# A change to a kernel

A Trainium2 kernel in Tile for eight cores. Each change is traced through the code before it is run; then its result is given, and at the end why.

## The inputs

From the reference program:

~~~python
kernel_name = 'mk_conv_preact_d2_conv_nchw32_r2_93db34'
~~~

The reference program's inputs, by name, type and shape, before any split over the cores:

~~~text
x: bfloat16 [8, 32, 256, 256]
L0_conv_finsler_params: bfloat16 [32, 6]
L1_conv_proj_w: bfloat16 [32, 32, 1, 1]
L1_conv_proj_b: bfloat16 [32]
L1_conv_dw_w: bfloat16 [32, 1, 3, 3]
L1_conv_dw_b: bfloat16 [32]
L1_conv_bn_g: bfloat16 [32]
L1_conv_bn_b: bfloat16 [32]
L1_conv_off_w: bfloat16 [2, 32, 1, 1]
~~~

## The kernel

This version passes the check below.

~~~python
import contextlib
import numpy as np
import ml_dtypes
import concourse.bass as bass
import concourse.tile as tile
from concourse import mybir
from concourse.kernels.custom_comms.operand import get_peer_info
from concourse.libnrt import PhysicalAddress, logical_to_physical_core_id
BF = mybir.dt.bfloat16
F32 = mybir.dt.float32
I32 = mybir.dt.int32
AF = mybir.ActivationFunctionType
ALU = mybir.AluOpType
AX = mybir.AxisListType
PW = 266
UW = 26 * PW + 16
YW = 258
GROUPS = [list(range(8))]
NEG = -1e30
def input_shard_spec():
    ch = ("core_a", "core_b", "hbm")
    return {"x": (None, ch, None, None), "L0_conv_finsler_params": (ch, None)}
def _consts():
    co = np.arange(-5, 6, dtype=np.float64)
    yy, xx = np.meshgrid(co, co, indexing="ij")
    rho = np.hypot(yy, xx)
    th = np.arctan2(yy, xx)
    basis = np.stack([np.cos(((k + 1) // 2) * th) if k % 2 else np.sin(((k + 1) // 2) * th) for k in range(1, 7)])
    basis = basis.reshape(6, 121)
    e = 1.3 / 0.3
    nu = 0.3 * 1.3 ** (-e)
    tab = (nu * rho**e).reshape(121)
    tabp = np.full(128, 1e30)
    tabp[:121] = tab
    bp = np.zeros((6, 128))
    bp[:, :121] = basis
    p = np.arange(128)
    avb = (p[:, None] // 16 == p[None, :] // 16) / 32.0
    avg = (p[:, None] // 16 == (p[None, :] % 32) // 4) / (2 * 65536.0)
    gsel = np.stack([(p % 4) // 2 == 0, (p % 4) // 2 == 1], 1).astype(float)
    edge = np.stack([p % 16 == 0, p % 16 == 15], 1).astype(float)
    avo = (p[:, None] % 32 == p[None, :] % 32) / 32.0
    m0 = np.zeros((128, 3, 4))
    me = np.zeros((128, 3, 4))
    for q in range(128):
        for dy in range(3):
            for ro in range(4):
                m0[q, dy, ro] = float(q // 32 - ro == dy - 1)
    me[0:32, 0, 0] = 1
    me[32:64, 2, 3] = 1
    me[64, 0, 0] = 1
    me[96, 2, 3] = 1
    for j in range(4):
        for dy in range(3):
            for ro in range(4):
                me[65 + j, dy, ro] = float(j - ro == dy - 1)
    selr = (p[:, None] // 32 == p[None, :] // 32).astype(float)
    ident = np.eye(128)
    f = np.concatenate([avb, avg, avo, ident, m0.reshape(128, 12), me.reshape(128, 12), selr, gsel, edge, (1 - edge) * 3e38], 1).astype(np.float32)
    return e, bp.astype(np.float32), np.tile(tabp.astype(np.float32), (128, 1)), f
def _route(arm, rank):
    dst = logical_to_physical_core_id(arm.logical - arm.logical % 8 + rank, arm.node_id_4)
    pa = PhysicalAddress.from_phys(dst, node_id=arm.node_id_4)
    peer = get_peer_info(arm.pa, pa)
    return peer.peer_pid, peer.peer_routing_id, peer.peer_dma_mask
def kernel(tc, ins, outs):
    nc = tc.nc
    core = nc.partition_id()
    x, fp = ins["x"], ins["L0_conv_finsler_params"]
    out = outs[0]
    e_exp, bp_np, tab_np, cf_np = _consts()
    bp_d = nc.inline_tensor(bp_np, "cbasis")
    tab_d = nc.inline_tensor(tab_np, "ctab")
    cf_d = nc.inline_tensor(cf_np, "cmats")
    eye_d = nc.inline_tensor(np.concatenate([np.eye(128), -np.eye(128)], 1).astype(ml_dtypes.bfloat16), "ceye")
    idx_d = nc.inline_tensor(np.tile(np.arange(128, dtype=np.float32), (4, 1)), "cidx")
    ind = np.zeros((6, 64, YW), np.float32)
    ind[:, :, 1:257] = 1
    ind[0, 0] = 0
    ind[5, 63] = 0
    ind_d = nc.inline_tensor(ind.reshape(6, 64 * YW).astype(ml_dtypes.bfloat16), "cind")
    ydr = [nc.dram_tensor(f"ydr{i}", (8, 16, 4096), BF) for i in range(4)]
    NCH = 16
    NS = 3
    QC = 64 // NCH
    stg = [nc.dram_tensor(f"stg{k}", (32, QC, 4, 256), BF) for k in range(NCH)]
    xap = x[:, :, :, :]
    def xsrc(off, dims):
        return bass.AP(xap.tensor, xap.offset + off, dims)
    with tc.sbuf_pool(name="c", bufs=1) as cp, tc.sbuf_pool(name="A", bufs=1) as A, contextlib.ExitStack() as es:
        cf = cp.tile([128, cf_np.shape[1]], F32, name="cf")
        avb, avg, avo, ident = (cf[:, 128 * j : 128 * (j + 1)] for j in range(4))
        m0 = cf[:, 512:524]
        me = cf[:, 524:536]
        selr = cf[:, 536:664]
        gsel = cf[:, 664:666]
        edge, inner = cf[:, 666:668], cf[:, 668:670]
        tab = cp.tile([128, 128], F32, name="tab")
        bt = cp.tile([6, 128], F32, name="bt")
        idxf = cp.tile([4, 128], F32, name="idxf")
        fpb = cp.tile([6, 4], BF, name="fpb")
        fpT = cp.tile([6, 4], F32, name="fpT")
        fpx = cp.tile([6, 4, 128], F32, name="fpx")
        kneg = cp.tile([128, 4, 128], F32, name="kneg")
        lst = cp.tile([4, 264], I32, name="lst")
        q0 = cp.tile([1, 4, 128], F32, name="q0")
        eye = cp.tile([128, 256], BF, name="eye")
        W0 = cp.tile([128, 3, 128], BF, name="W0")
        WE = cp.tile([128, 3, 128], BF, name="WE")
        B0 = cp.tile([128, 3, 128], F32, name="B0")
        BE = cp.tile([128, 3, 128], F32, name="BE")
        bnp = cp.tile([128, 4], F32, name="bnp")
        offw = cp.tile([128, 2, 128], BF, name="offw")
        Y0 = A.tile([128, 64, YW], BF, name="Y0")
        svr = cp.tile([128, 4], F32, name="svr")
        ball = cp.tile([128, 8, 2], F32, name="ball")
        L0 = es.enter_context(tc.sbuf_pool(name="L0", bufs=1))
        BIG = L0.tile([128, 3 * UW], BF, name="BIG")
        X3 = L0.tile([128, 7168], BF, name="X3")
        cc = es.enter_context(
            tc.collective(
                replica_groups=GROUPS,
                shared_outs=[d[:, :, :] for d in ydr] + [BIG[:], X3[:], svr[:], ball[:]],
                sems=6 + 8 * NS,
            )
        )
        v = nc.vector
        with tc.psum_pool(name="ps0", bufs=1) as ps0:
            X = [BIG[:, i * UW : (i + 1) * UW] for i in range(3)] + [X3[:, 0:UW]]
            E = BIG[:, 0 : 64 * YW].rearrange("p (q c) -> p q c", c=YW)
            WORK = L0.tile([128, 4 * 4096], BF, name="WORK")
            WORK2 = L0.tile([128, 4 * 4096 + 64], BF, name="WORK2")
            wk = [W[:, 4096 * j : 4096 * j + 4096].rearrange("p (r c) -> p r c", c=256) for W in (WORK, WORK2) for j in range(4)]
            acc, y, ev, rl, vt, va, vp = wk[0:2], wk[2], wk[3], wk[4], wk[5], wk[6], wk[7]
            jk = va
            VP2 = L0.tile([128, 4096], BF, name="VP2")
            vp2 = VP2[:].rearrange("p (r c) -> p r c", c=256)
            nc.scalar.dma_start(fpb[:], fp[:, :].rearrange("c k -> k c"), allow_slow_non_contiguous=True)
            nc.scalar.dma_start(bt[:], bp_d[:, :])
            nc.scalar.dma_start(tab[:], tab_d[:, :])
            nc.scalar.dma_start(idxf[:], idx_d[:, :])
            nc.scalar.dma_start(cf[:], cf_d[:, :])
            nc.scalar.dma_start(eye[:], eye_d[:, :])
            v.memset(X[0][0:1, 0 : 5 * PW], 0.0)
            for i in range(4):
                xr = X[i][:, 0 : 26 * PW].rearrange("p (r c) -> p r c", c=PW)
                for b in range(8):
                    base = (b * 4 + i) * 65536
                    lo, hi = (1, 16) if i + b == 0 else (0, 15) if (i, b) == (3, 7) else (0, 16)
                    nc.sync.dma_start(
                        xr[b * 16 + lo : b * 16 + hi, :, 5:261], xsrc(base + (16 * lo - 5) * 256, [[4096, hi - lo], [256, 26], [1, 256]])
                    )
                    if i + b == 0:
                        nc.sync.dma_start(xr[0:1, 5:26, 5:261], xsrc(0, [[4096, 1], [256, 21], [1, 256]]))
                    if (i, b) == (3, 7):
                        nc.sync.dma_start(xr[127:128, 0:21, 5:261], xsrc(base + 235 * 256, [[4096, 1], [256, 21], [1, 256]]))
                        nc.sync.dma_start(xr[127:128, 21:26, 5:261], xsrc(base, [[4096, 1], [256, 5], [1, 256]]))
            xv = [X[i][:, 0 : 26 * PW].rearrange("p (r c) -> p r c", c=PW) for i in range(4)]
            v.tensor_copy(fpT[:], fpb[:])
            v.tensor_copy(fpx[:], fpT[:].unsqueeze(2).to_broadcast([6, 4, 128]))
            pk = ps0.tile([4, 128], F32, name="pk")
            pkb = ps0.tile([128, 4, 128], F32, name="pkb")
            kk = L0.tile([4, 128], F32, name="kk")
            nc.tensor.matmul(pk[:], lhsT=fpT[:], rhs=bt[:], start=True, stop=True)
            for i in range(4):
                nc.tensor.matmul(pkb[:, i, :], lhsT=fpx[:, i, :], rhs=bt[:], start=True, stop=True)
            nc.scalar.activation(kk[:], pk[:], AF.Exp, scale=-e_exp)
            nc.scalar.activation(kneg[:], pkb[:], AF.Exp, scale=-e_exp)
            v.tensor_tensor(kk[:], kk[:], tab[0:4, :], op=ALU.mult)
            v.tensor_tensor(kneg[:], kneg[:], tab[:].unsqueeze(1).to_broadcast([128, 4, 128]), op=ALU.mult)
            v.tensor_scalar(kk[:], kk[:], 1000.0, 16.0, op0=ALU.min, op1=ALU.mult)
            v.tensor_scalar(kk[:], kk[:], 1.0, 0.0, op0=ALU.subtract, op1=ALU.max)
            ki = L0.tile([4, 128], I32, name="ki")
            kf = L0.tile([4, 128], F32, name="kf")
            ks = L0.tile([4, 128], F32, name="ks")
            v.tensor_copy(ki[:], kk[:])
            v.tensor_copy(kf[:], ki[:])
            v.scalar_tensor_tensor(kf[:], kf[:], -128.0, idxf[:], op0=ALU.mult, op1=ALU.subtract)
            v.memset(kf[:, 60:61], 1.0)
            for j in range(16):
                v.max(ks[:, 8 * j : 8 * j + 8], kf[:])
                v.match_replace(kf[:], ks[:, 8 * j : 8 * j + 8], kf[:], -1e9)
            v.tensor_scalar(kf[:, 0:8], ks[:, 1:9], -1.0, None, op0=ALU.mult)
            v.memset(kf[:, 8:9], 60.0)
            v.tensor_scalar(kf[:, 9:128], ks[:, 9:128], -1.0, None, op0=ALU.mult)
            v.tensor_copy(ki[:], kf[:])
            qi = L0.tile([4, 128], I32, name="qi")
            qf = L0.tile([4, 128], F32, name="qf")
            v.tensor_scalar(qi[:], ki[:], 7, None, op0=ALU.logical_shift_right)
            v.tensor_copy(qf[:], qi[:])
            v.tensor_scalar(qf[:], qf[:], 1 / 16.01, -0.001, op0=ALU.mult, op1=ALU.add)
            nc.gpsimd.dma_start(q0[:], qf[:])
            v.tensor_scalar(ki[:], ki[:], 127, None, op0=ALU.bitwise_and)
            v.memset(ki[:, 121:128], 60)
            l2 = lst[:, 0:256].rearrange("p (n two) -> p n two", two=2)
            v.tensor_copy(l2[:, :, 1], ki[:])
            v.tensor_scalar(qi[:], ki[:], 745, None, op0=ALU.mult)
            v.tensor_scalar(qi[:], qi[:], 13, None, op0=ALU.logical_shift_right)
            v.tensor_scalar(qi[:], qi[:], 255, None, op0=ALU.mult)
            v.tensor_tensor(l2[:, :, 0], qi[:], ki[:], op=ALU.add)
            st = L0.tile([128, 4, 8, 6], F32, name="st")
            ag = L0.tile([128, 4, 2], F32, name="ag")
            me2 = L0.tile([128, 2, 2], F32, name="me2")
            gs = L0.tile([128, 2, 4], F32, name="gs")
            pst = ps0.tile([128, 2], F32, name="pst")
            pb32 = L0.tile([128, 2], F32, name="pb32")
            caps = L0.tile([128, 4], F32, name="caps")
            def moments(gp):
                i, j = 2 * gp, 2 * gp + 1
                for s in range(8):
                    v.bn_stats(st[:, i, s, :], xv[i][:, 5 + 2 * s : 7 + 2 * s, 5:261])
                nc.scalar.activation(jk, xv[j][:, 5:21, 5:261], AF.Identity, accum_out=ag[:, j, 0:1])
                nc.scalar.activation(jk, xv[j][:, 5:21, 5:261], AF.Square, accum_out=ag[:, j, 1:2])
                v.bn_aggr(ag[:, i, :], st[:, i, :, :])
                sq = L0.tile([128, 2], F32, name=f"sq{gp}")
                v.tensor_scalar(ag[:, j, :], ag[:, j, :], 1 / 4096.0, None, op0=ALU.mult)
                v.tensor_tensor(sq[:, 0:1], ag[:, i, 0:1], ag[:, i, 0:1], op=ALU.mult)
                v.tensor_tensor(sq[:, 0:1], sq[:, 0:1], ag[:, i, 1:2], op=ALU.add)
                v.tensor_tensor(me2[:, gp, 0:1], ag[:, i, 0:1], ag[:, j, 0:1], op=ALU.add)
                v.tensor_tensor(me2[:, gp, 1:2], sq[:, 0:1], ag[:, j, 1:2], op=ALU.add)
            def group_stats(gp, ps):
                i, j = 2 * gp, 2 * gp + 1
                sq = L0.tile([128, 2], F32, name=f"sv{gp}")
                nc.tensor.matmul(ps, lhsT=avb, rhs=me2[:, gp, :], start=True, stop=True, skip_group_check=True)
                v.tensor_copy(gs[:, gp, 0:2], ps)
                v.tensor_tensor(sq[:, 0:1], gs[:, gp, 0:1], gs[:, gp, 0:1], op=ALU.mult)
                v.tensor_tensor(sq[:, 0:1], gs[:, gp, 1:2], sq[:, 0:1], op=ALU.subtract)
                v.tensor_scalar(sq[:, 0:1], sq[:, 0:1], 0.0, 1e-5, op0=ALU.max, op1=ALU.add)
                nc.scalar.sqrt(gs[:, gp, 1:2], sq[:, 0:1])
                v.reciprocal(gs[:, gp, 2:3], gs[:, gp, 1:2])
                v.scalar_tensor_tensor(gs[:, gp, 3:4], gs[:, gp, 0:1], -1.0, gs[:, gp, 2:3], op0=ALU.mult, op1=ALU.mult)
                pad = L0.tile([128, 1], F32, name=f"pad{gp}")
                v.scalar_tensor_tensor(pad[:], gs[:, gp, 1:2], -364.0, gs[:, gp, 0:1], op0=ALU.mult, op1=ALU.add)
                pb = L0.tile([128, 1], BF, name=f"pb{gp}")
                v.tensor_copy(pb[:], pad[:])
                v.tensor_copy(pb32[:, gp : gp + 1], pb[:])
                top, bot = caps[:, 2 * gp : 2 * gp + 1], caps[:, 2 * gp + 1 : 2 * gp + 2]
                v.tensor_tensor(caps[:, 2 * gp : 2 * gp + 2], edge, pb32[:, gp : gp + 1].to_broadcast([128, 2]), op=ALU.mult)
                v.tensor_tensor(caps[:, 2 * gp : 2 * gp + 2], caps[:, 2 * gp : 2 * gp + 2], inner, op=ALU.add)
                for c in (i, j):
                    t = X[c]
                    xr = xv[c]
                    v.tensor_copy(xr[:, :, 0:5], pb[:].unsqueeze(2).to_broadcast([128, 26, 5]))
                    v.tensor_copy(xr[:, :, 261:266], pb[:].unsqueeze(2).to_broadcast([128, 26, 5]))
                    v.tensor_copy(t[:, 26 * PW : UW], pb[:].to_broadcast([128, 16]))
                    for rows, cap in ((slice(0, 5), top), (slice(21, 26), bot)):
                        v.tensor_scalar(xr[:, rows, 5:261], xr[:, rows, 5:261], cap, pb32[:, gp : gp + 1], op0=ALU.min, op1=ALU.max)
                v.tensor_scalar(
                    kneg[:, i : i + 2, :], kneg[:, i : i + 2, :], gs[:, gp, 1:2], -1.0, op0=ALU.mult, op1=ALU.mult
                )
            moments(0)
            group_stats(0, pst[:])
            wp, g = A, nc.gpsimd
            pjb = wp.tile([128, 32], BF, name="pjb")
            pb0 = wp.tile([128, 32], F32, name="pb0")
            pbe = wp.tile([128, 32], F32, name="pbe")
            pbb = wp.tile([128, 32], BF, name="pbb")
            dwb = wp.tile([128, 288], BF, name="dwb")
            dwf = wp.tile([128, 9, 32], F32, name="dwf")
            t9 = wp.tile([128, 9, 32], F32, name="t9")
            owb = wp.tile([128, 2], BF, name="owb")
            owf = wp.tile([128, 2], F32, name="owf")
            bnb = wp.tile([128, 3], BF, name="bnb")
            pw = ins["L1_conv_proj_w"]
            for r in range(4):
                nc.gpsimd.dma_start(owb[32 * r : 32 * r + 32, :], ins["L1_conv_off_w"][:, :, :, :].rearrange("a c u v -> c (a u v)"), allow_slow_non_contiguous=True)
                for j, nm in enumerate(("L1_conv_dw_b", "L1_conv_bn_g", "L1_conv_bn_b")):
                    nc.gpsimd.dma_start(bnb[32 * r : 32 * r + 32, j : j + 1], ins[nm][:].unsqueeze(1))
                nc.gpsimd.dma_start(pjb[32 * r : 32 * r + 32, :], pw[:, :, 0, 0].rearrange("o c -> c o"), allow_slow_non_contiguous=True)
            nc.gpsimd.dma_start(pbb[:], ins["L1_conv_proj_b"][:].partition_broadcast(128))
            nc.gpsimd.dma_start(dwb[:], ins["L1_conv_dw_w"][:, :, :, :].rearrange("o u a b -> (o u a b)").partition_broadcast(128))
            g.tensor_copy(dwf[:], dwb[:].rearrange("p (o t) -> p t o", t=9))
            g.tensor_copy(pb0[:], pjb[:])
            g.tensor_copy(pbe[0:64, :], pjb[0:64, :])
            g.tensor_copy(pbe[64:128, :], pbb[64:128, :])
            g.tensor_copy(owf[:], owb[:])
            g.tensor_copy(bnp[:, 0:3], bnb[:])
            for pbx, mm, BB in ((pb0, m0, B0), (pbe, me, BE)):
                g.tensor_tensor(t9[:], dwf[:], pbx[:].unsqueeze(1).to_broadcast([128, 9, 32]), op=ALU.mult)
                B4 = BB[:].rearrange("p x (r o) -> p x r o", r=4)
                t33 = t9[:].rearrange("p (a b) o -> p a b o", b=3)
                tm = wp.tile([128, 3, 4, 32], F32, name="tm_" + ("a" if BB is B0 else "b"))
                for dy in range(3):
                    g.tensor_tensor(
                        B4 if dy == 0 else tm[:],
                        t33[:, dy].unsqueeze(2).to_broadcast([128, 3, 4, 32]),
                        mm[:, dy * 4 : dy * 4 + 4].unsqueeze(1).unsqueeze(3).to_broadcast([128, 3, 4, 32]),
                        op=ALU.mult,
                    )
                    if dy:
                        g.tensor_tensor(B4, B4, tm[:], op=ALU.add)
            for a in range(2):
                g.tensor_scalar(offw[:, a, :], selr, owf[:, a : a + 1], None, op0=ALU.mult)
        bnd = cp.tile([128, 4, 4], F32, name="bnd")
        trow = cp.tile([1, 4, 128], F32, name="trow")
        tq = cp.tile([1, 4, 4], F32, name="tq")
        cmp = cp.tile([1, 128], F32, name="cmp")
        cnt = cp.tile([1, 4, 2], I32, name="cnt")
        ys = cp.tile([128, 4, 2], F32, name="ys")
        yl = cp.tile([128, 2, 4], F32, name="yl")
        sv = cp.tile([128, 2, 2], F32, name="sv")
        eyeP, eyeN = eye[:, 0:128], eye[:, 128:256]
        def window_max(i):
            xi = xv[i]
            v.tensor_tensor(vt[:, 0:13, :], xi[:, 0:13, 5:261], xi[:, 13:26, 5:261], op=ALU.max)
            v.tensor_tensor(vt[:, 0:6, :], vt[:, 0:6, :], vt[:, 7:13, :], op=ALU.max)
            v.tensor_tensor(vt[:, 0:3, :], vt[:, 0:3, :], vt[:, 4:7, :], op=ALU.max)
            v.tensor_tensor(vt[:, 0:2, :], vt[:, 0:2, :], vt[:, 2:4, :], op=ALU.max)
            v.tensor_reduce(bnd[:, i, 0:1], vt[:, 0:2, :], axis=AX.XY, op=ALU.max)
        with tc.psum_pool(name="psD", bufs=1) as psD:
            D = psD.tile([128, 16, 256], F32, name="D")
            def entry(eng, i, pos, what):
                o = 2 * pos + what
                ap = lst[i : i + 1, o : o + 1] if isinstance(pos, int) else lst[i : i + 1, bass.ds(o, 1)]
                return eng.value_load(ap, min_val=0, max_val=120 if what else 10 * PW + 10)
            def window(i, off):
                return X[i][:, bass.ds(off, 16 * PW)].rearrange("p (r c) -> p r c", c=PW)[:, :, 0:256]
            def kconst(i, kx):
                return kneg[:, i, :][:, bass.ds(kx, 1)]
            def max_tap(i, a, pos, by, first=False, t=vp):
                src = window(i, entry(by, i, pos, 0))
                k = kconst(i, entry(by, i, pos, 1))
                if first:
                    v.tensor_scalar(a, src, k, None, op0=ALU.add)
                    return
                if by is v:
                    t = vt
                    v.tensor_scalar(t, src, k, None, op0=ALU.add)
                elif by is nc.scalar:
                    t = va
                    for h in (slice(0, 8), slice(8, 16)):
                        nc.scalar.activation(t[:, h, :], src[:, h, :], AF.Identity, bias=k)
                else:
                    nc.gpsimd.tensor_tensor(t, src, k.unsqueeze(2).to_broadcast([128, 16, 256]), op=ALU.add)
                v.tensor_tensor(a, t, a, op=ALU.max)
            def mm(lhsT, sec, src, start=False):
                for h in (0, 1):
                    rows = slice(4 * sec + 2 * h, 4 * sec + 2 * h + 2)
                    nc.tensor.matmul(D[:, rows, :], lhsT=lhsT, rhs=src[:, rows, :], start=start, stop=True, skip_group_check=True)
            def pool_sub(i, pos, t):
                src = window(i, entry(nc.gpsimd, i, pos, 0))
                k = kconst(i, entry(nc.gpsimd, i, pos, 1))
                nc.gpsimd.tensor_tensor(t, src, k.unsqueeze(2).to_broadcast([128, 16, 256]), op=ALU.add)
            def chain_tap(i, pos, prev, first=False):
                cur = window(i, entry(nc.tensor, i, pos, 0))
                old = window(i, entry(nc.tensor, i, prev, 0))
                k = kconst(i, entry(nc.scalar, i, pos, 1))
                for sec in range(4):
                    rows = slice(4 * sec, 4 * sec + 4)
                    mm(eyeP, sec, cur, start=first)
                    mm(eyeN, sec, old)
                    if not first:
                        mm(eyeN, sec, rl)
                    nc.scalar.activation(rl[:, rows, :], D[:, rows, :], AF.Relu, bias=k)
            def finish_chain(i, last):
                old = window(i, entry(nc.tensor, i, last, 0))
                for sec in range(4):
                    rows = slice(4 * sec, 4 * sec + 4)
                    mm(eyeN, sec, old)
                    mm(eyeN, sec, rl)
                    nc.scalar.activation(ev[:, rows, :], D[:, rows, :], AF.Identity, scale=-1.0)
            def merge(i):
                v.tensor_tensor(acc[i % 2], ev, acc[i % 2], op=ALU.max)
            def finish(i):
                g = gs[:, i // 2]
                nc.scalar.activation(ev, acc[i % 2], AF.Identity, scale=g[:, 2:3], bias=g[:, 3:4], accum_out=ys[:, i, 0:1])
                v.tensor_tensor(y, ev, xv[i][:, 5:21, 5:261], op=ALU.add)
                nc.scalar.activation(jk, y, AF.Square, accum_out=ys[:, i, 1:2])
                exchange(i)
            def exchange(i):
                inc = cc.remote_dma_broadcast_einops(
                    ydr[i][:, :, :], y.rearrange("p r c -> p (r c)"), remote_sem=cc.sems[i], rearrange="R (S a) f -> S R a f"
                )
                cc.wait_inc(cc.sems[i], inc, acquire=[ydr[i][:, :, :]])
                y4 = ydr[i][:, :, :].rearrange("R a (k r c) -> R (a k) r c", r=4, c=256)
                for r in range(4):
                    nc.sync.dma_start(Y0[r * 32 + i : r * 32 + 32 : 4, :, 1:257], y4[:, :, r, :])
            def finish_last(i, last):
                g = gs[:, i // 2]
                a = acc[i % 2]
                old = window(i, entry(nc.tensor, i, last, 0))
                with tc.block():
                    for sec in range(4):
                        mm(eyeN, sec, old)
                        mm(eyeN, sec, rl)
                for sec in range(5):
                    with tc.block():
                        if sec < 4:
                            rows = slice(4 * sec, 4 * sec + 4)
                            v.scalar_tensor_tensor(a[:, rows, :], D[:, rows, :], -1.0, a[:, rows, :], op0=ALU.mult, op1=ALU.max)
                            nc.scalar.activation(
                                ev[:, rows, :], a[:, rows, :], AF.Identity, scale=g[:, 2:3], bias=g[:, 3:4], accum_out=yl[:, 0, sec : sec + 1]
                            )
                        if sec > 0:
                            rows = slice(4 * sec - 4, 4 * sec)
                            v.tensor_tensor(y[:, rows, :], ev[:, rows, :], xv[i][:, 1 + 4 * sec : 5 + 4 * sec, 5:261], op=ALU.add)
                            nc.scalar.activation(jk[:, rows, :], y[:, rows, :], AF.Square, accum_out=yl[:, 1, sec - 1 : sec])
                exchange(i)
                v.tensor_reduce(ys[:, i, :], yl[:], axis=AX.X, op=ALU.add)
            def load_e(i):
                y4 = ydr[i][:, :, :].rearrange("R a (k r c) -> R (a k) r c", r=4, c=256)
                nc.sync.dma_start(E[i:32:4, 1:64, 1:257], y4[:, 0:63, 3, :])
                nc.sync.dma_start(E[32 + i : 64 : 4, 0:63, 1:257], y4[:, 1:64, 0, :])
            def bound(i, a):
                v.tensor_tensor(vt[:, 0:8, :], a[:, 0:8, :], a[:, 8:16, :], op=ALU.min)
                v.tensor_tensor(vt[:, 0:4, :], vt[:, 0:4, :], vt[:, 4:8, :], op=ALU.min)
                v.tensor_tensor(vt[:, 0:2, :], vt[:, 0:2, :], vt[:, 2:4, :], op=ALU.min)
                v.tensor_reduce(bnd[:, i, 1:2], vt[:, 0:2, :], axis=AX.XY, op=ALU.min)
                v.tensor_tensor(bnd[:, i, 2:3], bnd[:, i, 0:1], bnd[:, i, 1:2], op=ALU.subtract)
                v.tensor_tensor(bnd[:, i, 2:3], bnd[:, i, 2:3], gs[:, i // 2, 2:3], op=ALU.mult)
                nc.gpsimd.dma_start(trow[:, i, :], bnd[:, i, 2:3])
                if i == 0:
                    moments(1)
                if i < 3:
                    window_max(i + 1)
                v.tensor_reduce(tq[:, i, 0:1], trow[:, i, :], axis=AX.X, op=ALU.max)
                v.tensor_scalar(cmp[:], q0[:, i, :], tq[:, i, 0:1], None, op0=ALU.is_le)
                v.tensor_reduce(tq[:, i, 1:2], cmp[:], axis=AX.X, op=ALU.add)
                v.tensor_scalar(tq[:, i, 1:2], tq[:, i, 1:2], 121.0, 15.0, op0=ALU.min, op1=ALU.max)
                v.tensor_scalar(cnt[:, i, 0:1], tq[:, i, 1:2], -9.0, 147.0, op0=ALU.add, op1=ALU.mult)
                v.tensor_scalar(cnt[:, i, 1:2], cnt[:, i, 0:1], 10, None, op0=ALU.logical_shift_right)
            window_max(0)
            sems = None
            for i in range(4):
                a = acc[i % 2]
                with tc.block():
                    for e, by in enumerate((v, v, nc.scalar, nc.gpsimd)):
                        max_tap(i, a, e, by, first=e == 0)
                    for e in range(2):
                        chain_tap(i, 9 + e, 8 + e, first=e == 0)
                    if i > 0:
                        merge(i - 1)
                with tc.block():
                    for e, by in enumerate((v, v, v, v, nc.gpsimd)):
                        max_tap(i, a, 4 + e, by)
                    for e in range(2):
                        chain_tap(i, 11 + e, 10 + e)
                    if i > 0:
                        finish(i - 1)
                with tc.block():
                    for e in range(2):
                        chain_tap(i, 13 + e, 12 + e)
                    bound(i, a)
                    if i == 3:
                        nc.sync.dma_start(E[64:69, :, :].rearrange("p q c -> p (q c)"), ind_d[0:5, :])
                        nc.sync.dma_start(E[96:97, :, :].rearrange("p q c -> p (q c)"), ind_d[5:6, :])
                        for j in range(3):
                            load_e(j)
                nr = nc.values_load(cnt[0:1, i, 1:2], min_val=0, max_val=16)
                loop = tc.For_i(0, nr, 1, iteration_sync="reg_based", keep_semaphores=True, semaphores=sems)
                with loop as it:
                    for e, t in ((0, vp), (1, vp2)):
                        pool_sub(i, it * 7 + (15 + e), t)
                    for e, by in ((2, v), (3, v), (4, nc.scalar)):
                        max_tap(i, a, it * 7 + (15 + e), by)
                    for t in (vp, vp2):
                        v.tensor_tensor(a, t, a, op=ALU.max)
                    for e in range(2):
                        chain_tap(i, it * 7 + (20 + e), it * 7 + (14 if e == 0 else 20))
                sems = loop.semaphores
                if i < 3:
                    finish_chain(i, nr * 7 + 14)
                    if i == 0:
                        group_stats(1, D[:, 0, 0:2])
                else:
                    finish_last(i, nr * 7 + 14)
            for i in range(4):
                v.scalar_tensor_tensor(ys[:, i, 0:1], ag[:, i, 0:1], 4096.0, ys[:, i, 0:1], op0=ALU.mult, op1=ALU.add)
            for gp in range(2):
                v.tensor_tensor(sv[:, gp, :], ys[:, 2 * gp, :], ys[:, 2 * gp + 1, :], op=ALU.add)
            inc = cc.remote_dma_broadcast_einops(svr[:], sv[:].rearrange("p a b -> p (a b)"), remote_sem=cc.sems[4], rearrange="R (S a) f -> S (R a) f")
            cc.wait_inc(cc.sems[4], inc, acquire=[svr[:]])
        Y1 = WORK2[:, 0 : 64 * 257].rearrange("p (q c) -> p q c", c=257)
        load_e(3)
        for i in range(4):
            y4 = ydr[i][:, :, :].rearrange("R a (k r c) -> R (a k) r c", r=4, c=256)
            for r in range(4):
                ps = slice(r * 32 + i, r * 32 + 32, 4)
                if r < 3:
                    nc.sync.dma_start(Y1[ps, :, 0:256], y4[:, :, r + 1, :])
                else:
                    nc.sync.dma_start(Y1[ps, 0:63, 0:256], y4[:, 1:64, 0, :])
        H = WORK[:, 0:16384].rearrange("p (q c) -> p q c", c=256)
        ag2 = cp.tile([128, 8], F32, name="ag2")
        half = cp.tile([128, 1], F32, name="half")
        v.memset(half[:], 0.5)
        dgf = cp.tile([128, 128], F32, name="dgf")
        dg = cp.tile([128, 2, 128], BF, name="dg")
        s4 = cp.tile([128, 4], F32, name="s4")
        with tc.psum_pool(name="ps1", bufs=4) as ps1, tc.psum_pool(name="ps1b", bufs=1) as ps1b:
            pg = ps1b.tile([128, 4], F32, name="pg")
            nc.tensor.matmul(pg[:], lhsT=avg, rhs=svr[:], start=True, stop=True)
            v.tensor_scalar(ag2[:, 0:2], pg[:, 0:2], gsel[:, 0:1], None, op0=ALU.mult)
            v.scalar_tensor_tensor(ag2[:, 0:2], pg[:, 2:4], gsel[:, 1:2], ag2[:, 0:2], op0=ALU.mult, op1=ALU.add)
            mb = cp.tile([128, 2], BF, name="mb")
            v.memset(mb[:], 0.0)
            v.tensor_copy(mb[:, 0:1], ag2[:, 0:1])
            v.tensor_copy(mb[0:64, 1:2], ag2[0:64, 0:1])
            v.tensor_tensor(ag2[:, 2:3], ag2[:, 0:1], ag2[:, 0:1], op=ALU.mult)
            v.tensor_tensor(ag2[:, 2:3], ag2[:, 1:2], ag2[:, 2:3], op=ALU.subtract)
            v.tensor_scalar(ag2[:, 2:3], ag2[:, 2:3], 0.0, 1e-5, op0=ALU.max, op1=ALU.add)
            nc.scalar.sqrt(ag2[:, 1:2], ag2[:, 2:3])
            v.tensor_copy(Y0[:, :, 0], mb[:, 0:1].to_broadcast([128, 64]))
            v.tensor_copy(Y0[:, :, 257], mb[:, 0:1].to_broadcast([128, 64]))
            v.tensor_copy(E[0:64, :, 0], mb[0:64, 0:1].to_broadcast([64, 64]))
            v.tensor_copy(E[0:64, :, 257], mb[0:64, 0:1].to_broadcast([64, 64]))
            v.tensor_copy(E[0:32, 0, :], mb[0:32, 0:1].to_broadcast([32, YW]))
            v.tensor_copy(E[32:64, 63, :], mb[32:64, 0:1].to_broadcast([32, YW]))
            v.reciprocal(ag2[:, 3:4], ag2[:, 1:2])
            se = cp.tile([128, 1], F32, name="se")
            v.memset(se[:], 1.0)
            v.tensor_copy(se[0:64, :], ag2[0:64, 3:4])
            v.tensor_scalar(W0[:], B0[:], ag2[:, 3:4], None, op0=ALU.mult)
            v.tensor_scalar(WE[:], BE[:], se[:], None, op0=ALU.mult)
            v.scalar_tensor_tensor(ag2[:, 4:5], ag2[:, 0:1], -1.0, ag2[:, 3:4], op0=ALU.mult, op1=ALU.mult)
            pbias = ps1b.tile([128, 1], F32, name="pbias")
            for dx in range(3):
                nc.tensor.matmul(pbias[:], lhsT=W0[:, dx, :], rhs=mb[:, 0:1], start=(dx == 0), stop=False)
                nc.tensor.matmul(pbias[:], lhsT=WE[:, dx, :], rhs=mb[:, 1:2], start=False, stop=(dx == 2))
            hb = cp.tile([128, 1], F32, name="hb")
            v.tensor_tensor(hb[:], bnp[:, 0:1], pbias[:], op=ALU.subtract)
            st3 = cp.tile([128, 32, 6], F32, name="st3")
            with tc.block():
                for q in range(32):
                    pc = ps1.tile([128, 2, 256], F32, name="pc")
                    for dx in range(3):
                        nc.tensor.matmul(pc[:], lhsT=W0[:, dx, :], rhs=Y0[:, 2 * q : 2 * q + 2, dx : dx + 256], start=(dx == 0), stop=False)
                    for dx in range(3):
                        nc.tensor.matmul(pc[:], lhsT=WE[:, dx, :], rhs=E[:, 2 * q : 2 * q + 2, dx : dx + 256], start=False, stop=(dx == 2))
                    nc.scalar.activation(H[:, 2 * q : 2 * q + 2, :], pc[:], AF.Identity, bias=hb[:])
                    v.bn_stats(st3[:, q, :], H[:, 2 * q : 2 * q + 2, :])
            v.bn_aggr(ag2[:, 6:8], st3[:])
            bst = cp.tile([128, 2], F32, name="bst")
            v.tensor_tensor(bst[:, 0:1], ag2[:, 6:7], ag2[:, 6:7], op=ALU.mult)
            v.tensor_tensor(bst[:, 1:2], ag2[:, 7:8], bst[:, 0:1], op=ALU.add)
            v.tensor_copy(bst[:, 0:1], ag2[:, 6:7])
            inc = cc.remote_dma_broadcast_einops(ball[:], bst[:], remote_sem=cc.sems[5], repeat="R p f -> S p R f")
            cc.wait_inc(cc.sems[5], inc, acquire=[ball[:]])
            v.tensor_scalar(dgf[:], ident, ag2[:, 3:4], None, op0=ALU.mult)
            v.tensor_copy(dg[:, 0, :], dgf[:])
            v.tensor_tensor(dg[:, 1, :], dgf[:], dg[:, 0, :], op=ALU.subtract)
            v.tensor_copy(Y1[:, :, 256], mb[:, 0:1].to_broadcast([128, 64]))
            v.tensor_copy(Y1[96:128, 63, :], mb[96:128, 0:1].to_broadcast([32, 257]))
            bsum = cp.tile([128, 2], F32, name="bsum")
            v.tensor_reduce(bsum[:], ball[:].rearrange("p r f -> p f r"), axis=AX.X, op=ALU.add)
            pb2 = ps1b.tile([128, 2], F32, name="pb2")
            nc.tensor.matmul(pb2[:], lhsT=avo, rhs=bsum[:], start=True, stop=True)
            v.tensor_copy(s4[:, 0:2], pb2[:])
            v.tensor_tensor(s4[:, 2:3], s4[:, 0:1], s4[:, 0:1], op=ALU.mult)
            v.tensor_tensor(s4[:, 2:3], s4[:, 1:2], s4[:, 2:3], op=ALU.subtract)
            v.tensor_scalar(s4[:, 2:3], s4[:, 2:3], 0.0, 1e-5, op0=ALU.max, op1=ALU.add)
            nc.scalar.sqrt(s4[:, 1:2], s4[:, 2:3])
            v.reciprocal(s4[:, 2:3], s4[:, 1:2])
            v.tensor_tensor(s4[:, 2:3], s4[:, 2:3], bnp[:, 1:2], op=ALU.mult)
            v.tensor_tensor(s4[:, 3:4], s4[:, 2:3], s4[:, 0:1], op=ALU.mult)
            v.tensor_tensor(s4[:, 3:4], bnp[:, 2:3], s4[:, 3:4], op=ALU.subtract)
        TT = v.tensor_tensor
        n = QC * 256
        t0, t1 = (BIG[:, j * n : (j + 1) * n].rearrange("p (q c) -> p q c", c=256) for j in range(2))
        slot = [w.rearrange("p (b f) -> p b f", b=7) for w in (BIG[:, 6 * n : 13 * n], BIG[:, 13 * n : 20 * n], X3[:, 0 : 7 * n])]
        with tc.psum_pool(name="ps2", bufs=2) as ps2:
            def offsets(k):
                hk = H[:, k * QC : (k + 1) * QC, :]
                nc.scalar.activation(hk, hk, AF.Gelu, bias=s4[:, 3:4], scale=s4[:, 2:3])
                pos = []
                for u in range(QC // 2):
                    po = ps2.tile([128, 2, 512], F32, name="po")
                    for a in range(2):
                        nc.tensor.matmul(po[:, a, :], lhsT=offw[:, a, :], rhs=H[:, k * QC + 2 * u : k * QC + 2 * u + 2, :], start=True, stop=True)
                    pos.append(po)
                return pos
            def weights(k, pos):
                ww = BIG[:, (2 + (k % 2) * 2) * n :][:, 0 : 2 * n].rearrange("p (a q c) -> p a q c", a=2, c=256)
                for u, po in enumerate(pos):
                    nc.scalar.activation(ww[:, :, 2 * u : 2 * u + 2, :], po[:].rearrange("p a (q c) -> p a q c", c=256), AF.Tanh)
                nc.scalar.activation(ww[:, 1], ww[:, 1], AF.Identity, scale=0.5, bias=half[:])
                return ww
            def result(k, wy):
                pr = ps2.tile([128, QC, 256], F32, name="pr")
                for u in range(QC // 2):
                    rs = slice(2 * u, 2 * u + 2)
                    gl = slice(k * QC + 2 * u, k * QC + 2 * u + 2)
                    nc.tensor.matmul(pr[:, rs, :], lhsT=eyeP, rhs=Y0[:, gl, 1:257], start=True, stop=False)
                    for a in range(2):
                        nc.tensor.matmul(pr[:, rs, :], lhsT=dg[:, a, :], rhs=H[:, gl, :], start=False, stop=False)
                    for a in range(2):
                        nc.tensor.matmul(pr[:, rs, :], lhsT=dg[:, a, :], rhs=wy[:, rs, :], start=False, stop=(a == 1))
                return pr
            def store_result(k, pr):
                nc.scalar.activation(H[:, k * QC : (k + 1) * QC, :], pr[:], AF.Identity, bias=ag2[:, 4:5])
            with tc.block():
                nxt = weights(0, offsets(0))
            prev = pr = None
            for k in range(NCH):
                sl = slice(k * QC, (k + 1) * QC)
                ww = nxt
                if k + 1 < NCH:
                    with tc.block():
                        pos = offsets(k + 1)
                if k > 0:
                    with tc.block():
                        pr = result(k - 1, prev)
                with tc.block():
                    if k + 1 < NCH:
                        nxt = weights(k + 1, pos)
                    wy, wx = ww[:, 0], ww[:, 1]
                    TT(t0, Y0[:, sl, 2:258], Y0[:, sl, 1:257], op=ALU.subtract)
                    TT(t1, Y1[:, sl, 1:257], Y1[:, sl, 0:256], op=ALU.subtract)
                    v.tensor_scalar(wy, wy, 0.5, 0.5, op0=ALU.mult, op1=ALU.add)
                    TT(t0, t0, wx, op=ALU.mult)
                    TT(t1, t1, wx, op=ALU.mult)
                    TT(H[:, sl, :], t0, Y0[:, sl, 1:257], op=ALU.add)
                    TT(t1, t1, Y1[:, sl, 0:256], op=ALU.add)
                    TT(t1, t1, H[:, sl, :], op=ALU.subtract)
                    TT(wy, t1, wy, op=ALU.mult)
                if k > 0:
                    with tc.block():
                        store_result(k - 1, pr)
                prev = wy
            with tc.block():
                store_result(NCH - 1, result(NCH - 1, prev))
            flat = "c q r w -> (c q r w)"
            ov = out[:, :, :, :].rearrange("b c (q r) w -> r (b c) q w", r=4)
            oi = out[:, :, :, :].rearrange("b c (k g h) w -> k b c g (h w)", k=NCH, g=4)
            for arm in tc.SwitchCoreId([mybir.EngineType.Pool, mybir.EngineType.SP], n=256):
                rank = arm.logical % 8
                if rank == 0:
                    peers = [_route(arm, r) for r in range(1, 8)]
                    cc.wait_entry_barrier(synchronizes=[])
                    for k in range(NCH):
                        sl = slice(k * QC, (k + 1) * QC)
                        j = k % NS
                        with tc.block():
                            for r in range(4):
                                nc.sync.dma_start(ov[r][0:32, sl, :], H[32 * r : 32 * r + 32, sl, :])
                            for b in (1, 4, 2, 5, 3, 6, 7):
                                pid, rid, mask = peers[b - 1]
                                d = slot[j][:, b - 1, :]
                                cc.wait_inc(cc.sems[6 + NS + 7 * j + b - 1], mask.bit_count(), acquire=[d])
                                nc.sync.dma_start(oi[k][b], d)
                                if k + NS < NCH:
                                    cc.remote_sem_update(
                                        cc.sems[6 + j], pid=pid, routing_id=rid, dma_engine_mask=mask & -mask, release=[d]
                                    )
                    continue
                pid, rid, mask = _route(arm, 0)
                for k in range(NCH):
                    sl = slice(k * QC, (k + 1) * QC)
                    for r in range(4):
                        nc.sync.dma_start(stg[k][:, :, r, :], H[32 * r : 32 * r + 32, sl, :])
                    if k >= NS:
                        cc.wait_inc(cc.sems[6 + k % NS], 1, block_collective=True)
                    cc.remote_dma(
                        slot[k % NS][:, rank - 1, :],
                        stg[k][:, :, :, :].rearrange(flat).rearrange("(p f) -> p f", p=128),
                        remote_sem=cc.sems[6 + NS + 7 * (k % NS) + rank - 1],
                        pid=pid,
                        routing_id=rid,
                        dma_engine_mask=mask,
                    )
        tc.clear_semaphores(sems)
~~~

## The check

Each version is built for the chip and then run in the instruction-level simulator with its race detector on. The run must end, and the outputs must be finite and agree with the reference within bounds. A version can fail by a data race, a semaphore race, a deadlock, NaN or inf, wrong values, a read of memory that it has not written, or a refusal by the build. The simulator fills memory that was never written with NaN and refuses most reads of bytes that still belong to an earlier tile. Tile gives a tile its slot at its first write; tiles of one tag take their slots in the order in which the code first writes them, while other ready work may be reordered; a deadlock over slots is found when the kernel is built. The race detector takes semaphore waits and drains, with what follows from them, as order. Queue order serves between TensorE's matmuls and transposes, except in the row-tile case below; on another engine it does not order a compute instruction's write after an earlier compute instruction's read, whatever the distance. It also counts as data races, when nothing orders them, two engines on one PSUM bank and 32-partition quadrant, reads included; two matmuls from different row tiles of one tiling mode into one bank and quadrant; and two Pool instructions in which different Q7 cores both read or both write the same 16 partitions, the cores being counted from each operand's start partition. A wait on an engine's compute instruction covers its earlier compute instructions. Most reads of SBUF or PSUM bytes last written under another tensor's name are refused, padding included.

## Change 1, to the kernel above

~~~diff
--- before.py
+++ after.py
@@ -482,8 +482,6 @@
                     nc.sync.dma_start(Y1[ps, 0:63, 0:256], y4[:, 1:64, 0, :])
         H = WORK[:, 0:16384].rearrange("p (q c) -> p q c", c=256)
         ag2 = cp.tile([128, 8], F32, name="ag2")
-        half = cp.tile([128, 1], F32, name="half")
-        v.memset(half[:], 0.5)
         dgf = cp.tile([128, 128], F32, name="dgf")
         dg = cp.tile([128, 2, 128], BF, name="dg")
         s4 = cp.tile([128, 4], F32, name="s4")
@@ -573,7 +571,6 @@
                 ww = BIG[:, (2 + (k % 2) * 2) * n :][:, 0 : 2 * n].rearrange("p (a q c) -> p a q c", a=2, c=256)
                 for u, po in enumerate(pos):
                     nc.scalar.activation(ww[:, :, 2 * u : 2 * u + 2, :], po[:].rearrange("p a (q c) -> p a q c", c=256), AF.Tanh)
-                nc.scalar.activation(ww[:, 1], ww[:, 1], AF.Identity, scale=0.5, bias=half[:])
                 return ww
             def result(k, wy):
                 pr = ps2.tile([128, QC, 256], F32, name="pr")
@@ -590,35 +587,29 @@
                 nc.scalar.activation(H[:, k * QC : (k + 1) * QC, :], pr[:], AF.Identity, bias=ag2[:, 4:5])
             with tc.block():
                 nxt = weights(0, offsets(0))
-            prev = pr = None
+            with tc.block():
+                pos = offsets(1)
             for k in range(NCH):
                 sl = slice(k * QC, (k + 1) * QC)
                 ww = nxt
                 if k + 1 < NCH:
                     with tc.block():
-                        pos = offsets(k + 1)
-                if k > 0:
-                    with tc.block():
-                        pr = result(k - 1, prev)
+                        nxt = weights(k + 1, pos)
                 with tc.block():
-                    if k + 1 < NCH:
-                        nxt = weights(k + 1, pos)
+                    if k + 2 < NCH:
+                        pos = offsets(k + 2)
                     wy, wx = ww[:, 0], ww[:, 1]
                     TT(t0, Y0[:, sl, 2:258], Y0[:, sl, 1:257], op=ALU.subtract)
                     TT(t1, Y1[:, sl, 1:257], Y1[:, sl, 0:256], op=ALU.subtract)
-                    v.tensor_scalar(wy, wy, 0.5, 0.5, op0=ALU.mult, op1=ALU.add)
+                    v.tensor_scalar(ww, ww, 0.5, 0.5, op0=ALU.mult, op1=ALU.add)
                     TT(t0, t0, wx, op=ALU.mult)
                     TT(t1, t1, wx, op=ALU.mult)
                     TT(H[:, sl, :], t0, Y0[:, sl, 1:257], op=ALU.add)
                     TT(t1, t1, Y1[:, sl, 0:256], op=ALU.add)
                     TT(t1, t1, H[:, sl, :], op=ALU.subtract)
                     TT(wy, t1, wy, op=ALU.mult)
-                if k > 0:
-                    with tc.block():
-                        store_result(k - 1, pr)
-                prev = wy
-            with tc.block():
-                store_result(NCH - 1, result(NCH - 1, prev))
+                with tc.block():
+                    store_result(k, result(k, wy))
             flat = "c q r w -> (c q r w)"
             ov = out[:, :, :, :].rearrange("b c (q r) w -> r (b c) q w", r=4)
             oi = out[:, :, :, :].rearrange("b c (k g h) w -> k b c g (h w)", k=NCH, g=4)
~~~

### Trace

**1. The hunks, in order.**
- Hunk 1 drops `half` (pool `c`, [128,1] F32) and its `v.memset(half[:], 0.5)`.
- Hunk 2 drops the ScalarE affine on `ww[:, 1]` in `weights`, so `weights` now returns raw tanh in both halves.
- Hunk 3 primes `pos = offsets(1)` before the loop, moves `weights(k + 1, pos)` to the head of the iteration, and issues `offsets(k + 2)` in the VectorE block. It also widens the affine from `wy` to `ww`, and does `store_result(k, result(k, wy))` in the same iteration. Tags touched are `po` and `pr` in `ps2`; buffers are the two `ww` regions of `BIG`, `t0`, `t1` and `H`.

**2. Removed names.** Is `half` read elsewhere? Its only reader was `bias=half[:]`, which left in hunk 2. The outer `prev` and `pr` were read only by the removed result and store calls. The `prev` in `chain_tap` is a parameter, and `pr` inside `result` is local. Pool `c` shrinks, so no space sum is needed.

**3. Which `pos` does each `weights` get?** `NCH` is 16.
- Before the loop: `weights(0, offsets(0))`, then `pos = offsets(1)`.
- k=0: `weights(1, pos)` consumes offsets(1), then `pos` becomes offsets(2).
- k=7: `weights(8, pos)` uses the offsets(8) made at k=6, then offsets(9) is made.
- k=13: `weights(14, ...)`, then offsets(15), since 15 < 16.
- k=14: `weights(15, pos)`; 16 < 16 is false, so no offsets.
- k=15: neither guard holds, and `ww = nxt` is chunk 15.

Each chunk gets Gelu once, and its tanh reads its own logits. The index chain is right.

**4. PSUM slots.** A `po` is [128,2,512] F32, 4 KiB per partition, two banks. With `bufs=2` the tag takes four banks; `pr` is [128,4,256] F32, also 4 KiB, and takes the other four. The total is eight, the size of PSUM. `QC // 2` is 2, so one `offsets` call fills both `po` slots. Can a first write wait on a reader issued after it? offsets(1) waits on the Tanh reads of offsets(0), which stand in the preceding block. At k=0, offsets(2) waits on the reads in `weights(1, pos)`, issued one block earlier. At k=7, offsets(9) waits on `weights(8, ...)`. Every release precedes the need for the slot, and `pos` is rebound only after its old tiles were consumed. `pr` gets one tile per iteration, read by `store_result` in the same block, so result(k) reuses the slot of k-2 after its read. No slot cycle exists.

**5. Banks and accumulation.** Each `po[:, a, :]` is 512 fp32, exactly one bank, with `start=True, stop=True`. Each `pr[:, rs, :]` is 2 x 256 fp32, again one bank. The two u groups therefore sit in different banks, and one group's `start` clears nothing of the other. This is the zero-region rule of the Trainium skill's page "PSUM — Partial Sum Buffer". Now offsets(k+2) on TensorE shares a block with VectorE work; do they meet in a bank? The `TT` lines and the `tensor_scalar` use only `BIG`, `Y0`, `Y1` and `H`, all SBUF. ScalarE reads of `po` and `pr` are of tracked tiles, and two live tiles share no bank.

**6. The widened affine, legality.** `v.tensor_scalar(ww, ww, 0.5, 0.5, ...)` takes `ww` of shape [128,2,4,256] bf16. With n = 4*256 = 1024, strides are 1024, 256, 1: contiguous, three free dims. The kernel's `g.tensor_tensor` into `tm` already carries three free dims, and this pattern folds to one run of 2048. Input and output are the same SBUF bytes with the same pattern, immediates are numbers, and no PSUM is involved. Does the in-place hazard of the two-port mode apply? The VectorE page of the Trainium skill describes partial overlap, where one port overwrites elements the other has yet to read. Here each element is written to its own address only, so a shifted overlap does not arise.

**7. The widened affine, value and order.** `wy, wx = ww[:, 0], ww[:, 1]` are views, taken before the operation, on the same bytes. `wx` is first read at `TT(t0, t0, wx, ...)`, which stands after the `tensor_scalar`; both lines above it use only `Y0` and `Y1`. So `wx` is 0.5*tanh+0.5 when multiplied. Formerly ScalarE made the same affine from the bf16 tanh with a bf16 output; the rounding point is the same. Is it applied twice anywhere? `weights` no longer applies it, and each chunk enters the block once.

**8. Reuse of the `ww` regions.** Chunk k sits at columns 2n to 4n for even k, and 4n to 6n for odd k. `weights(k + 1)` overwrites the region of k-1. At k=1, weights(2) writes 2048..4095, last used by chunk 0. Chunk 0's last readers are the `wx` multiplies, for `wx`, and, for `wy`, the `wy` matmuls in `result(0, wy)`, issued at the end of k=0. Previously that result came later, but also ahead of `weights`. At k=14, weights(15) follows result(13). All are accesses to tile `BIG`, so Tile emits waits on TensorE and VectorE before the ScalarE write. At k=1, VectorE's work is on 4096..6143. `t0`, `t1` end at 2n and the slots start at 6n, so neither is touched.

**9. `H`.** In iteration k, VectorE writes `H[:, sl, :]` for chunk k, while Gelu and the logits matmul act on chunk k+2: at k=0, rows 0..3 against 8..11. The logits of chunk k read `H` at k-2 or earlier, before `TT(H[:, sl, :], ...)` replaces it with the top interpolation. Then `result(k, wy)` reads `H` chunk k and the updated `wy`, and `store_result` overwrites that chunk after reading `pr`, whose last matmuls are the `wy` ones. TensorE completes in order, so a wait on them covers the `H` reads. Chunk 2's Gelu moves ahead of chunk 0's result only, and no rows overlap.

**10. The sending section.** Do peers get to rank 0's slots earlier? Slot 0 overlaps `E`. A peer's first `remote_dma` reads `stg[0]`, from `H` chunk 0, which depends on `s4` and hence on `ball`, including rank 0's contribution after its convolution. That contribution depends on all of `st3`, so rank 0's `E` reads are done. No semaphore line changes, and no wait was removed with the deleted blocks.

**11. Weighing.** No fault was met. The riskiest new access is offsets(k+2) taking both `po` slots during iteration k; `nxt = weights(k + 1, pos)` in the block before closes it. Second is the affine on all of `ww`, closed by the contiguous view and the later `wx` read. The forecast is that the version passes, with unseen builder behaviour the remaining doubt.

Verdict before the run: it passes the check (chance of passing: 94 in 100).

### Result

The version passed the check.

## Why change 1 passed

A near version deadlocked:

~~~text
concourse.bass_interp.DeadlockException: Deadlock detected!
Tile po_4050 (needed by I-4051, InstMatmult from kernel.py::567) is waiting for a slot of tag 'po' (without tag= or offset=, a tile's tag is its name) of pool 'ps2' (bufs=2); all of that tag's slots are held by po_4040, po_4043.
If the tiles on a line above must be live at the same time, raise bufs= for their tag or give some of them another tag.
Core 0, ins I-4052, InstMatmult from kernel.py::567 deadlocked waiting for instruction I-4051, InstMatmult from kernel.py::567 to start in instruction I-4052
[cut]
~~~

From that version to this one:

~~~diff
--- before.py
+++ after.py
@@ -593,7 +593,8 @@
                 sl = slice(k * QC, (k + 1) * QC)
                 ww = nxt
+                if k + 1 < NCH:
+                    with tc.block():
+                        nxt = weights(k + 1, pos)
                 with tc.block():
-                    if k + 1 < NCH:
-                        nxt = weights(k + 1, pos)
                     if k + 2 < NCH:
                         pos = offsets(k + 2)
~~~

The easiest place to break was the `po` tag. `ps2` has `bufs=2`, `offsets` fills `QC // 2` = 2 tiles, so one unread chunk of logits holds both slots. Only the Tanh reads in `weights` free them. Here `nxt = weights(k + 1, pos)` stands in its own `tc.block()` ahead of the block with `pos = offsets(k + 2)`, so the frees lie in an earlier block than the first write that needs them.

The near version put both lines in one block. Its message reports a matmul of `offsets` (I-4051) waiting for tag 'po', with both slots held by po_4040 and po_4043; these are likely the two tiles of `offsets(1)`, with po_4050 the first of `offsets(2)` at k=0. The visible part names no Tanh, so how the scheduler ordered the two halves of the block is not shown. Sharing a block is not fatal in itself: the `pc` loop runs 32 tiles through `bufs=4` inside one `tc.block()` and passes. The rule, from the message, is that a tile waits until a slot of its tag is free; the code supplies the two-slot limit and the split.

The values hold because `v.tensor_scalar(ww, ww, 0.5, 0.5, ...)` precedes both multiplies by `wx`.

On a chip. No chip run of this version is shown, and a pass in the simulator leaves that open.

The trace in hindsight. The forecast was right. Step 4 decided it: two `po` tiles per `offsets` call, two slots, and Tanh reads "issued one block earlier"; the closing step again names that preceding block. The near run confirms that this placement mattered.

Two slips. The first is in step 7: "both lines above it use only `Y0` and `Y1`". They also write `t0` and `t1`, columns 0..2047 of `BIG`; `ww` starts at 2048, so the conclusion stands. The second is in step 9: "Chunk 2's Gelu moves ahead of chunk 0's result only". Before the change `offsets(2)` already stood ahead of `result(0, ...)`, at the head of k=1; what it newly precedes is chunk 0's VectorE lines. Those touch rows 0..3 of `H` and the Gelu rows 8..11, so no rows overlap and that conclusion stands too.

The pass settles, for the simulator, the doubts about `po` slots, reuse of the `ww` regions and the single affine. No step rests on left-out lines; the scheduling inside a `tc.block()` stayed unseen.

To carry over. When software-pipelining a Tile loop whose PSUM tag has just enough slots for one stage, count the tiles per stage and check that the reads freeing them stand in an earlier `tc.block()` than the next stage's first writes.
